# A change to a kernel

A Trainium2 kernel in raw Bass. Each change is traced through the code before it is run; then its result is given, and at the end why.

## The inputs

From the reference program:

~~~python
kernel_name = 'mk_perceiver_d1_seqx_r4_77a807'
~~~

The reference program's inputs, by name, type and shape:

~~~text
x: float32 [64, 32, 256]
ctx_768: float32 [64, 257, 192]
mask_1x1xSxS2_bk0: bool [1, 1, 32, 257]
L0_xattn_ln_gamma: float32 [256]
L0_xattn_ln_beta: float32 [256]
L0_xattn_Wq: float32 [256, 1024]
L0_xattn_Wkv: float32 [192, 2048]
L0_xattn_Wo: float32 [1024, 256]
L0_xattn_bo: float32 [256]
L0_attn_ln_gamma: float32 [256]
L0_attn_ln_beta: float32 [256]
L0_attn_W_qkv: float32 [256, 768]
L0_attn_b_qkv: float32 [768]
L0_attn_W_proj: float32 [256, 256]
L0_attn_b_proj: float32 [256]
L0_ffn_W_r: float32 [256, 256]
L0_ffn_W_k: float32 [256, 256]
L0_ffn_W_v: float32 [256, 256]
L0_ffn_mu_r: float32 [256]
L0_ffn_mu_k: float32 [256]
~~~

## The kernel

This version passes the check below. Parts that the changes do not touch are left out, as marked.

~~~python
from contextlib import ExitStack
import concourse.bass as bass
from concourse import mybir
ALU = mybir.AluOpType
ACT = mybir.ActivationFunctionType
AX = mybir.AxisListType
F32 = mybir.dt.float32
F32R = mybir.dt.float32r
I32 = mybir.dt.int32
U8 = mybir.dt.uint8
P = 128
NB, NQ, DM = 64, 32, 256
NK, DC = 257, 192
NKF = 256
NH, DH = 16, 64
SH, SD = 16, 16
GB = 8
NG = NB // GB
TOK = GB * NQ
XT_TILES = TOK // P
HT = 4
NT = NH // HT
NPAIR = NH // 2
NCTX = 4
EPS = 1e-5
BIG = 3.0e38
MASKED = 1.0e30
# ... lines 28 to 50 stand in the diff
    with ExitStack() as es:
        def sb(name, shape, dt=F32):
# ... lines 53 to 69 left out
        G1, B1, G2, B2, MUR, MUK, MUR1, MUK1 = range(8)
# ... lines 71 to 77 left out
        headm = sb("headm", [P, 8])
# ... lines 79 to 81 left out
        left_h = sb("left_h", [P, 2, NB], F32R)
        left_l = sb("left_l", [P, 2, NB], F32R)
        leftr = sb("leftr", [P, 2, 16, GB])
        cx_in = [sb(f"cx_in{r}", [P, 2, 256]) for r in range(NCTX)]
        cT_h = [sb(f"cT_h{r}", [P, 2, NK + 1], F32R) for r in range(2)]
        cT_l = [sb(f"cT_l{r}", [P, 2, NK + 1], F32R) for r in range(2)]
# ... lines 88 to 95 left out
        prT = sb("prT", [P, 2, NH * NQ])
# ... lines 97 to 101 left out
        xn = sb("xn", [P, 2, DM])
# ... lines 103 to 105 left out
        x1 = sb("x1", [P, 2, DM])
        x2 = x1
        hn = sb("hn", [P, 2, DM])
        hT = sb("hT", [P, 2, TOK])
        q2T = sb("q2T", [P, 2, TOK])
        kT2 = hn
        kM = sb("kM", [P, 2, 8, P])
# ... lines 113 to 121 left out
        st = sb("st", [P, 3, 2, 6])
        mv = sb("mv", [P, 3, 2, 2])
        lw = sb("lw", [P, 3, 4, 2])
        li = sb("li", [P, 3, 2], I32)
        stage = acm[:].rearrange("p h t -> p (h t)")
# ... lines 127 to 136 left out
        probT, ac_main, ac_tail, aux, pre, post = (psum(n) for n in ("probT", "ac_main", "ac_tail", "aux", "pre", "post"))
# ... lines 138 to 143 left out
        x_in, xres_in, stored = sem("x_in"), sem("xres_in"), sem("stored")
        ctx_loaded = [sem(f"ctx_loaded{r}") for r in range(NCTX)]
        left_ready, col_ready = sem("left_ready"), sem("col_ready")
        aux_full, aux_free = sem("aux_full"), sem("aux_free")
        pre_full, pre_free = sem("pre_full"), sem("pre_free")
        post_full, post_free = sem("post_full"), sem("post_free")
        qk_full, qk_upper, qk_split, ctx_upper, kM_ready = (sem(n) for n in ("qk_full", "qk_upper", "qk_split", "ctx_upper", "kM_ready"))
        scores_done, scores_masked, exp_done = sem("scores_done"), sem("scores_masked"), sem("exp_done")
        recip_done, probs_ready, lastp_ready = sem("recip_done"), sem("probs_ready"), sem("lastp_ready")
        probT_full, probT_copied = sem("probT_full"), sem("probT_copied")
        ac_done, acm_copied, act_copied = sem("ac_done"), sem("acm_copied"), sem("act_copied")
        ln_link = [sem(f"ln_link{n}") for n in range(3)]
        ln_ready = [sem(f"ln_ready{n}") for n in range(3)]
# ... lines 157 to 165 left out
        def after(eng, s, value):
            if isinstance(value, int) and value <= 0:
                return
            eng.wait_ge(s, value)
        def alone(eng):
            eng.sem_inc(waits_passed)
        def nth(jobs, name, g):
            return g * len(jobs) + jobs.index(name) + 1
        def groups(eng, group):
            group(0, True, False)
            group(1, True, True)
# ... lines 177 to 190 stand in the diff
        N_WEIGHTS, N_STAGED, N_SMALL, N_SETUP, N_ZEROED = 7, 7, 9, 9, 5
        @block.sync
        def _(sp):
            def load_ctx(b, slot):
                rows = ctx_in[bass.ds(b, 1), 0:NKF, :].rearrange("o (k p) c -> p (o k) c", p=P)
# ... lines 196 to 199 left out
            sp.dma_start(xn[:], token_rows(x_rows, 0)).then_inc(x_in, 16)
            sp.dma_start(wk_main, Wkv[0:P, 0:NH * DH]).then_inc(staged_in, 16)
            sp.dma_start(wk_tail, Wkv[P:DC, 0:NH * DH]).then_inc(staged_in, 16)
            sp.dma_start(left_in[:, 0:DC], ctx_in[:, NKF, :]).then_inc(staged_in, 16)
            sp.dma_start(left_in[:, DC:256], ctx_in[:, NKF, P:DC]).then_inc(staged_in, 16)
# ... lines 205 to 245 left out
            sp.wait_ge(stored, 16 * NG)
        @block.gpsimd
        def _(pool):
# ... lines 249 to 255 left out
            for r in range(2):
                pool.memset(cT_h[r][:, :, NK].bitcast(F32), 0.0)
                last = pool.memset(cT_l[r][:, :, NK].bitcast(F32), 0.0)
# ... lines 259 to 269 stand in the diff
                for t in (2 * half, 2 * half + 1):
                    p = pr[j % 2][:, t, :]
                    last = pool.tensor_scalar(p, p, rsum[:, j % 2, t:t + 1], poison[:, 0:1], ALU.mult, ALU.mult)
                last.then_inc(probs_ready, 1)
                if half == 1:
                    if j == 0:
                        after(pool, aux_full, g * len(AUX))
                    pool.wait_ge(probs_ready, 2 * (g * GB + j) + 2)
                    alone(pool)
                    pool.tensor_copy(lastp[:, :, j], pr[j % 2][:, :, NKF]).then_inc(lastp_ready, 1)
            def job(name, g):
                if name == "XB":
                    pool.wait_ge(xres_in, 16 * (g + 1))
# ... lines 283 to 302 stand in the diff
            def group(g, has_pre, has_post):
# ... lines 304 to 330 stand in the diff
            pe.wait_ge(staged_in, 16 * N_STAGED)
            pe.transpose(banks[0][:, 0:NB], left_in[:, 0:P], ident[0:NB, 0:NB])
# ... lines 333 to 354 left out
            def pre_job(name, g):
                after(pe, pre_free, nth(PRE, name, g) - 1)
                if name == "XT":
                    after(pe, qk_split, g * len(QK))
                if name == "XT":
                    pe.wait_ge(ln_ready[0], g + 1)
                    last = transposes(pre, xn)
                else:
                    n = int(name[1])
                    for i in range(2):
                        for k in range(2):
                            last = pe.matmul(pre[:, i * TOK:(i + 1) * TOK], wq[:, k, (2 * n + i) * P:(2 * n + i + 1) * P],
                                             xnT[:, k, :], start=(k == 0), stop=(k == 1))
                last.then_inc(pre_full, 1)
# ... lines 369 to 417 left out
            def prob_transposes(g, j, half):
                n = 2 * (g * GB + j) + half
                pe.wait_ge(probs_ready, n + 1)
                after(pe, probT_copied, n)
                for m in range(2):
                    for i in range(2):
                        last = pe.transpose(probT[:, m * 256 + i * P:m * 256 + (i + 1) * P],
                                            pr[j % 2][:, 2 * half + i, m * P:(m + 1) * P], ident[:])
                last.then_inc(probT_full, 1)
            def weigh(g, j):
                pe.wait_ge(probT_copied, 2 * (g * GB + j) + 2)
                after(pe, acm_copied, g * GB + j)
                after(pe, act_copied, g * GB + j)
                c = cx_in[j % NCTX]
                for m in range(2):
                    pe.matmul(ac_main[:], c[:, m, 0:P], prT[:, m, :], start=(m == 0), stop=(m == 1))
                    by_pair = prT[:, m, :].rearrange("p (n r q) -> p n r q", r=2, q=NQ)
                    for r in range(2):
                        last = pe.matmul(ac_tail[r * 64:r * 64 + 64, 0:TOK], c[:, m, P:DC], by_pair[:, :, r, :],
                                         start=(m == 0), stop=(m == 1))
                last.then_inc(ac_done, 1)
            def post_job(name, g):
                if name not in POST:
# ... lines 441 to 447 stand in the diff
                        pe.wait_ge(acm_copied, (g + 1) * GB)
                        pe.wait_ge(act_copied, (g + 1) * GB)
                        pe.wait_ge(aux_free, (g + 1) * len(AUX))
                    for i in range(2):
                        p, half = 2 * n + i, slice(i * TOK, (i + 1) * TOK)
                        for r in range(2):
                            pe.matmul(post[r * 64:r * 64 + 64, half], wvn[:, (2 * p + r) * DH:(2 * p + r + 1) * DH],
# ... lines 455 to 521 left out
                elif name == "FV":
                    pe.wait_ge(ka_ready, g + 1)
                    for a in range(2):
                        for k in range(2):
# ... lines 526 to 567 stand in the diff
        @block.scalar
        def _(act):
            act.wait_ge(setup_full, 1)
            act.activation(left[:].rearrange("p k b -> p (k b)"), banks[0][:, 0:2 * NB], ACT.Copy)
            act.activation(left_h[:].rearrange("p k b -> p (k b)"), banks[0][:, 0:2 * NB], ACT.Copy).then_inc(left_upper, 1)
            for n, w in enumerate((wrT, wkT, wvT)):
                act.wait_ge(setup_full, 6 + n)
                act.activation(w[:].rearrange("p k d -> p (k d)"), banks[5 + n][:], ACT.Copy).then_inc(setup_copied, 1)
            act.wait_ge(small_in, 16 * N_SMALL)
            def pre_job(name, g):
                act.wait_ge(pre_full, nth(PRE, name, g))
                if name == "XT":
                    for k in range(2):
                        last = act.activation(xnT[:, k, :], pre[:, k * TOK:(k + 1) * TOK], ACT.Identity,
                                              bias=cols[:, B1, k:k + 1], scale=cols[:, G1, k:k + 1])
                else:
                    n = int(name[1])
                    last = act.activation(qT[:, 2 * n:2 * n + 2, :].rearrange("p n t -> p (n t)"), pre[:], ACT.Copy)
                last.then_inc(pre_free, 1)
            def qk_copy(n, g):
                act.wait_ge(qk_full, g * len(QK) + n + 1)
                kind, p = QK[n]
                src = qk_bank[n % 3][:].rearrange("p (i b q) -> p b i q", i=2, q=NQ)
                if kind == "main":
                    dst = qk_h[:, :, 2 * p * NQ:(2 * p + 2) * NQ].rearrange("p b (i q) -> p b i q", q=NQ)
                    act.activation(dst, src, ACT.Copy).then_inc(qk_upper, 1)
                else:
                    for r in range(2):
                        rows = slice(r * 64, r * 64 + 64)
# ... lines 597 to 606 stand in the diff
                    after(act, probT_full, 2 * (g * GB + j - 1))
# ... lines 608 to 630 stand in the diff
                if name[:2] == "OT":
                    n = int(name[2])
                    last = act.activation(qT[:, 2 * n:2 * n + 2, :].rearrange("p n t -> p (n t)"), post[:], ACT.Copy)
                elif name == "T2":
                    for k in range(2):
                        last = act.activation(hT[:, k, :], post[:, k * TOK:(k + 1) * TOK], ACT.Identity,
                                              bias=cols[:, B2, k:k + 1], scale=cols[:, G2, k:k + 1])
# ... lines 638 to 647 left out
                elif name == "T4":
                    for k in range(2):
                        last = act.activation(cvT[:, k, :], post[:, k * TOK:(k + 1) * TOK], ACT.Identity, bias=bcol[:, 4 + k:5 + k])
                elif name == "T3":
                    last = act.activation(x3T[:, :, :, 1:NQ + 1], post[:].rearrange("p (k b q) -> p k b q", k=2, q=NQ), ACT.Copy)
                elif name == "FK":
# ... lines 654 to 691 stand in the diff
            dve.wait_ge(ident_made, 2)
            dve.tensor_reduce(headm[:], ident[:].rearrange("p (h d) -> p h d", d=16), AX.X, ALU.add).then_inc(consts_made, 1)
            dve.tensor_reduce(seqm[:], ident[0:NQ, 0:NQ].rearrange("p (t b) -> p b t", b=GB), AX.X, ALU.add).then_inc(consts_made, 1)
            dve.tensor_reduce(leftm[:], ident[:].rearrange("p (r t b) -> p t r b", r=4, b=GB), AX.X, ALU.add).then_inc(consts_made, 1)
            dve.wait_ge(mask_in, 64)
            dve.tensor_reduce(poison[:, 1:2], mraw[:], AX.X, ALU.max).then_inc(consts_made, 1)
            dve.tensor_scalar(mbias[:], mraw[:], -MASKED, MASKED, ALU.mult, ALU.add).then_inc(consts_made, 1)
# ... lines 699 to 701 left out
            dve.tensor_tensor(poison[:, 0:1], poison[:, 0:1], poison[:, 1:2], ALU.mult).then_inc(setup_copied, 1)
            dve.wait_ge(left_upper, 1)
            dve.tensor_tensor(left_l[:].rearrange("p k b -> p (k b)"), banks[0][:, 0:2 * NB],
                              left_h[:].rearrange("p k b -> p (k b)"), ALU.subtract).then_inc(setup_copied, 1)
            dve.wait_ge(zeroed, 2)
            for n in range(4):
                dve.wait_ge(setup_full, 2 + n)
                src = banks[1 + n][:, 0:2 * DC].rearrange("p (i c) -> p i c", i=2)
                for r in range(2):
                    half = slice(r * 64, r * 64 + 64)
                    dst = nwk[half].rearrange("p (n r) c -> p n r c", r=2)[:, 2 * n:2 * n + 2, r, :]
# ... lines 713 to 745 stand in the diff
                src = qk_bank[n % 3][:].rearrange("p (i b q) -> p b i q", i=2, q=NQ)
                if kind == "main":
                    upper, dst = (t[:, :, 2 * p * NQ:(2 * p + 2) * NQ].rearrange("p b (i q) -> p b i q", q=NQ) for t in (qk_h, qk_l))
                    dve.tensor_tensor(dst, src, upper, ALU.subtract).then_inc(qk_split, 1)
                else:
                    heads = qk_t[:, :, 2 * p * NQ:(2 * p + 4) * NQ].rearrange("p b (i r q) -> p b i r q", r=2, q=NQ)
                    for r in range(2):
# ... lines 753 to 762 stand in the diff
                after(dve, exp_done, n - 1)
                alone(dve)
                dve.tensor_tensor_reduce(sm[:, t % 2, :], score[t % 2][:, 0:NK], mbias[:], DH ** -0.5, BIG,
                                         ALU.add, ALU.min, nmx[:, j % 2, t:t + 1]).then_inc(scores_masked, 1)
            def reciprocals(g, j, half):
# ... lines 768 to 777 stand in the diff
                                ac_tail[:, 0:TOK].rearrange("p (n q) -> p n q", q=NQ)).then_inc(act_copied, 1)
            def aux_job(name, g):
                if name[:2] == "LV":
                    n = int(name[2])
                    dve.wait_ge(aux_full, nth(AUX, name, g))
                    keep = leftm[:, 2 * n:2 * n + 2].rearrange("p t r -> p (t r)").unsqueeze(2).broadcast_to([P, 8, DH])
                    dve.tensor_tensor(lv[:, 8 * n:8 * n + 8, :], aux[:].rearrange("p (h d) -> p h d", d=DH), keep,
                                      ALU.mult).then_inc(aux_free, 1)
                elif name == "LT":
                    dve.wait_ge(aux_full, nth(AUX, name, g))
                    for r in range(4):
                        own = aux[0:NQ, r * NQ:(r + 1) * NQ].unsqueeze(1).broadcast_to([NQ, GB, NQ])
                        last = dve.tensor_tensor(spread[r * NQ:(r + 1) * NQ], own,
# ... lines 791 to 797 stand in the diff
                elif name in ("WO0", "WO1"):
                    a = int(name[2])
                    dve.wait_ge(post_full, nth(POST, name, g))
# ... lines 801 to 818 stand in the diff
                    rows = post[:].rearrange("p (h k) -> p h k", k=NQ)
                    dve.tensor_reduce(smx[:, a, :], rows, AX.X, ALU.max).then_inc(smx_ready, 1)
                    dve.wait_ge(smx_ready, 2 * g + a + 1)
                    dve.tensor_tensor(sc[:, a], rows, smx[:, a, :].unsqueeze(2).broadcast_to([P, SH, NQ]),
                                      ALU.subtract).then_inc(post_free, 1)
                elif name[:2] == "SM":
                    a = int(name[2])
                    dve.wait_ge(sexp_done, 2 * g + a + 1)
                    dve.tensor_reduce(ssm[:, a, :], sc[:, a], AX.X, ALU.add).then_inc(ssum_done, 1)
# ... lines 828 to 831 left out
                elif name == "VR":
                    dve.wait_ge(post_full, nth(POST, name, g))
# ... lines 834 to 837 left out
                    last.then_inc(post_free, 1)
                elif name == "PJ":
                    dve.wait_ge(post_full, nth(POST, name, g))
# ... lines 841 to 855 stand in the diff
                            last = dve.scalar_tensor_tensor(out=mix[:, 2 * s + k, :].rearrange("p (b q) -> p b q", q=NQ),
                                                            in0=x3T[:, k, :, 1:NQ + 1], scalar=cols[:, mu, k:k + 1],
                                                            in1=mixt[:, 2 * s + k, :].rearrange("p (b q) -> p b q", q=NQ),
                                                            op0=ALU.mult, op1=ALU.add)
                    last.then_inc(mixed, 1)
                elif name == "FR":
                    dve.wait_ge(post_full, nth(POST, name, g))
                    after(dve, y_ready, g)
                    dve.tensor_scalar(er.rearrange("p a c -> p (a c)"), post[:], EXP_MAX, None, ALU.max).then_inc(post_free, 1)
                elif name == "SG":
                    dve.wait_ge(er_exp, g + 1)
                    dve.tensor_scalar(er, er, 1.0, None, ALU.add).then_inc(er_one, 1)
                    dve.wait_ge(er_one, g + 1)
                    dve.reciprocal(er, er).then_inc(r_ready, 1)
                elif name == "FV":
                    dve.wait_ge(post_full, nth(POST, name, g))
# ... lines 872 to 924 stand in the diff
_OUTS = [((NB, NQ, DM), "float32")]
def kernel(**inputs):
# ... lines 927 to 932 left out
    for name in _INS:
        a = _np.ascontiguousarray(inputs[name])
        arrays[f"in_{name}_dram"] = a
        args.append(nc.dram_tensor(f"in_{name}_dram", a.shape, _mybir.dt.from_np(a.dtype), kind="ExternalInput").ap())
    for i, (shape, dtype) in enumerate(_OUTS):
        dt = _mybir.dt.from_np(_np.dtype(dtype))
        args.append(nc.dram_tensor(f"out_{i}_dram", shape, dt, kind="ExternalOutput").ap())
# ... lines 940 to 942 left out
~~~

## The check

Each version is built for the chip and then run in the instruction-level simulator with its race detector on. The run must end, and the outputs must be finite and agree with the reference within bounds. A version can fail by a data race, a semaphore race, a deadlock, NaN or inf, wrong values, a read of memory that it has not written, or a refusal by the build. The simulator fills memory that was never written with NaN and refuses most reads of bytes that still belong to an earlier tile.

## Change 1, to the kernel above

~~~diff
--- before.py
+++ after.py
@@ -28,23 +28,30 @@
 EXP_MAX = -87.0
 RSQRT_SEED = float(0x5F3759DF)
 NEWTON = 3
-AUX = [f"CT{j}" for j in range(GB)] + ["LV0", "LV1", "LT"]
 QK = [job for p in range(0, NPAIR, 2) for job in (("main", p), ("main", p + 1), ("tail", p))]
-PRE = ["XT", "Q0", "Q1", "Q2", "Q3"]
-POST = ["OT0", "OT1", "OT2", "OT3", "WO0", "WO1", "T2", "QT", "KT", "VR", "SC0", "SC1",
-        "PT0", "PT1", "PV", "T4", "PJ", "T3", "FR", "FK", "FV"]
-GAPS = [
-    [["XB", "OT0"], [], ["OT1"], [], ["OT2"], [], ["OT3"], []],
-    [["WO0"], [], [], ["WO1"], [], ["LN1"], [], []],
-    [["T2"], [], ["XT"], [], ["QT"], ["Q0"], [], ["KT"]],
-    [["KM0"], ["VR"], [], ["SC0"], ["Q1", "KM1"], [], ["SC1"], ["SM0"]],
-    [["SM1"], ["Q2"], [], ["PT0"], [], ["PT1"], [], ["PV"]],
-    [[], ["Q3"], ["T4"], [], ["PJ"], [], [], []],
-    [["T3"], ["MIX"], [], [], ["FR"], ["LV0"], ["FK"], []],
-    [["LV1"], ["SG"], [], ["FV"], [], [], [], []],
+STEPS = [
+    "CT XB OT0 S0 A0 R1 N1 P0 OT1 S1 A1 S2 R0 OT2 P1 A2 N0 S3 OT3 A3 AC A4".split(),
+    "CT WO0 S0 R1 N1 P0 S1 WO1 S2 R0 P1 B0 N0 S3 B1 AC B2".split(),
+    "CT B3 B4 S0 R1 T2 N1 P0 XT S1 S2 R0 QT P1 N0 X1 Q0 S3 AC KT".split(),
+    "CT KM0 S0 R1 VR N1 P0 KM1 S1 SC0 S2 E0 R0 Q1 P1 KM2 N0 S3 KM3 SC1 AC SM0 E1 W0".split(),
+    "CT SM1 W1 S0 R1 Q2 N1 P0 S1 PT0 S2 R0 P1 PT1 N0 S3 AC PV".split(),
+    "CT S0 R1 Q3 N1 P0 T4 S1 S2 R0 PJ P1 C0 N0 S3 C1 AC C2".split(),
+    "CT C3 C4 T3 S0 R1 M0 N1 P0 M1 S1 S2 R0 FR P1 LV0 N0 EZ S3 FK KA AC".split(),
+    "LV1 S0 R1 SG N1 P0 S1 FV YO S2 R0 P1 N0 S3 AC".split(),
+    "R1 N1 K0 P0 K1 K2 P1 K3 K4 K5 AC K6 LT K7 CT K8 K9 K10 K11".split(),
 ]
-TILE_AT = {1: 0, 3: 1, 4: 2, 6: 3}
-HALF_AT = {2: 0, 5: 1}
+FLOW = [name for step in STEPS for name in step]
+AUX = ["CT0"]
+for j, step in enumerate(STEPS[:GB]):
+    AUX += [f"CT{j + 1}" if name == "CT" else name for name in step if name in ("CT", "LV0", "LV1")]
+AUX.append("LT")
+PRE = [name for name in FLOW if name in ("XT", "Q0", "Q1", "Q2", "Q3")]
+POST = [name for name in FLOW if name in (
+    "OT0", "OT1", "OT2", "OT3", "WO0", "WO1", "T2", "QT", "KT", "VR", "SC0", "SC1", "PT0", "PT1", "PV", "T4",
+    "PJ", "T3", "FR", "FK", "FV")]
+FOR_PRE = PRE + ["A0", "A1", "A2", "A3", "A4"] + [f"K{n}" for n in range(len(QK))]
+CORE = ("CT", "S0", "S1", "S2", "S3", "R0", "R1", "N0", "N1", "P0", "P1", "AC", "LV0", "LV1", "LT")
+ON_DVE = ("OT1", "OT3", "P0")
 LN_LINKS = 5 + 3 * NEWTON
 def perceiver_layer(nc, x, ctx_in, mask, g1, be1, Wq, Wkv, Wo, bo, g2, be2, Wqkv, bqkv, Wproj, bproj,
                     Wr, Wk, Wv, mur, muk, out):
@@ -177,14 +184,24 @@
             with eng.Fori(2, NG - 1) as g:
                 group(g, True, True)
             group(NG - 1, False, True)
-        def jobs_at(j, piece, has_pre, has_post):
-            for name in GAPS[j][piece]:
-                if name in PRE or name == "LN1":
-                    if has_pre:
-                        yield name
-                elif name in AUX:
-                    yield name
-                elif has_post:
+        def group_jobs(g, has_pre, has_post):
+            for j, step in enumerate(STEPS):
+                for name in step:
+                    if name in CORE:
+                        if not (j == 0 and name in ("R1", "N1", "P0", "P1", "AC")) and not (j == GB and name == "CT" and not has_pre):
+                            yield j, name, g
+                    elif name in FOR_PRE:
+                        if has_pre:
+                            yield j, name, g + 1
+                    elif has_post:
+                        yield j, name, g - 1
+        def next_sequence(g, j):
+            return g * GB + j + 1 if j < GB else (g + 1) * GB
+        def next_context(g, j):
+            return (f"CT{j + 1}", g) if j < GB - 1 else ("CT0", g + 1)
+        def closing_jobs():
+            for name in FLOW:
+                if name not in CORE and name not in FOR_PRE:
                     yield name
         es.enter_context(nc.allow_non_contiguous_dma(reason="per-channel vectors, one element to a partition"))
         block = es.enter_context(nc.Block())
@@ -259,11 +276,12 @@
             last.then_inc(zeroed, 1)
             pool.memset(vb[:], 0.0).then_inc(zeroed, 1)
             pool.memset(x3T[:, :, :, 0], 0.0).then_inc(zeroed, 1)
-            def columns(g, j):
-                after(pool, scores_done, g * GB * NT + (j - 1) * NT)
+            def columns(b, name):
+                after(pool, scores_done, (b - 1) * NT)
                 alone(pool)
-                pool.tensor_copy(cT_h[j % 2][:, :, NKF], left_h[:, :, bass.ds(g * GB + j, 1)].rearrange("p k o -> p (k o)"))
-                pool.tensor_copy(cT_l[j % 2][:, :, NKF], left_l[:, :, bass.ds(g * GB + j, 1)].rearrange("p k o -> p (k o)")).then_inc(col_ready, 1)
+                r = int(name[2]) % 2
+                pool.tensor_copy(cT_h[r][:, :, NKF], left_h[:, :, bass.ds(b, 1)].rearrange("p k o -> p (k o)"))
+                pool.tensor_copy(cT_l[r][:, :, NKF], left_l[:, :, bass.ds(b, 1)].rearrange("p k o -> p (k o)")).then_inc(col_ready, 1)
             def normalise(g, j, half):
                 pool.wait_ge(recip_done, 2 * (g * GB + j) + half + 1)
                 alone(pool)
@@ -283,20 +301,20 @@
                     for a in range(2):
                         last = pool.tensor_tensor(xb[:, a, :], xb[:, a, :], bo_row[:], ALU.add)
                     last.then_inc(xb_ready, 1)
-                elif name == "T2":
+                elif name == "X1":
                     pool.wait_ge(post_free, nth(POST, "WO1", g))
                     for a in range(2):
                         last = pool.tensor_tensor(xb[:, a, :], x1[:, a, :], bp_row[:], ALU.add)
                     last.then_inc(x1b_ready, 1)
-                elif name in ("SM0", "SM1"):
-                    a = int(name[2])
+                elif name in ("W0", "W1"):
+                    a = int(name[1])
                     pool.wait_ge(srecip_done, 2 * g + a + 1)
                     pool.tensor_tensor(sc[:, a], sc[:, a], rs2[:, a, :].unsqueeze(2).broadcast_to([P, SH, NQ]),
                                        ALU.mult).then_inc(p2_ready, 1)
-                elif name == "FK":
+                elif name == "KA":
                     pool.wait_ge(post_free, nth(POST, "FK", g))
                     pool.tensor_tensor(ka, kr, kr, ALU.mult).then_inc(ka_ready, 1)
-                elif name == "FV":
+                elif name == "YO":
                     pool.wait_ge(post_free, nth(POST, "FV", g))
                     after(pool, stored, 16 * g)
                     pool.tensor_tensor(yo[:], er, x2[:], ALU.add).then_inc(y_ready, 1)
@@ -304,27 +322,21 @@
                 after(pool, aux_full, g * len(AUX))
                 alone(pool)
                 pool.tensor_copy(leftr[:], left[:, :, bass.ds(g * GB, GB)].unsqueeze(2).broadcast_to([P, 2, 16, GB])).then_inc(left_ready, 1)
-                columns(g, 0)
-                for j in range(GB):
-                    for piece in range(8):
-                        if piece == 0 and j < GB - 1:
-                            columns(g, j + 1)
-                        if piece == 2 and j > 0:
-                            normalise(g, j - 1, 1)
-                        if piece == 5:
-                            normalise(g, j, 0)
-                        for name in jobs_at(j, piece, has_pre, has_post):
-                            job(name, g - 1)
-                normalise(g, GB - 1, 1)
+                for j, name, own in group_jobs(g, has_pre, has_post):
+                    if name == "CT":
+                        columns(next_sequence(g, j), next_context(g, j)[0])
+                    elif name in ("N0", "N1"):
+                        half = int(name[1])
+                        normalise(g, j - half, half)
+                    else:
+                        job(name, own)
             pool.wait_ge(setup_copied, N_SETUP)
             pool.wait_ge(consts_made, 7)
             pool.wait_ge(weights_in, 16 * N_WEIGHTS)
+            columns(0, "CT0")
             groups(pool, group)
-            for j in range(GB):
-                for piece in range(8):
-                    for name in jobs_at(j, piece, False, True):
-                        if name not in AUX:
-                            job(name, NG - 1)
+            for name in closing_jobs():
+                job(name, NG - 1)
         @block.tensor
         def _(pe):
             pe.wait_ge(ident_made, 2)
@@ -441,7 +453,7 @@
                     return
                 after(pe, post_free, nth(POST, name, g) - 1)
                 if name[:2] == "SC":
-                    pe.wait_ge(kM_ready, 2 * g + int(name[2]) + 1)
+                    pe.wait_ge(kM_ready, 4 * g + 2 * int(name[2]) + 2)
                 if name[:2] == "OT":
                     n = int(name[2])
                     if n == 0:
@@ -526,42 +538,29 @@
                             last = pe.matmul(post[:, a * DM:(a + 1) * DM], ka[:, k, a * P:(a + 1) * P], wvT[:, k, :],
                                              start=(k == 0), stop=(k == 1))
                 last.then_inc(post_full, 1)
-            def job(name, g):
-                if name in PRE:
-                    pre_job(name, g + 1)
-                elif name in AUX:
-                    aux_job(name, g)
-                else:
-                    post_job(name, g - 1)
             def group(g, has_pre, has_post):
-                aux_job("CT0", g)
-                for j in range(GB):
-                    for piece in range(8):
-                        if piece == 0 and j < GB - 1:
-                            aux_job(f"CT{j + 1}", g)
-                        elif piece in TILE_AT:
-                            scores(g, j, TILE_AT[piece])
-                        elif piece in HALF_AT and j > 0:
-                            prob_transposes(g, j - 1, HALF_AT[piece])
-                        elif piece == 7 and j > 0:
-                            weigh(g, j - 1)
-                        for name in jobs_at(j, piece, has_pre, has_post):
-                            job(name, g)
-                for n in range(len(QK)):
-                    if n == 1:
-                        prob_transposes(g, GB - 1, 0)
-                    if n == 3:
-                        prob_transposes(g, GB - 1, 1)
-                    if n == 6:
-                        weigh(g, GB - 1)
-                    if n == 7:
-                        aux_job("LT", g)
-                    if has_pre:
-                        qk_job(n, g + 1)
+                for j, name, own in group_jobs(g, has_pre, has_post):
+                    if name == "CT":
+                        aux_job(*next_context(g, j))
+                    elif name in ("LV0", "LV1", "LT"):
+                        aux_job(name, g)
+                    elif name in ("S0", "S1", "S2", "S3"):
+                        scores(g, j, int(name[1]))
+                    elif name in ("P0", "P1"):
+                        prob_transposes(g, j - 1, int(name[1]))
+                    elif name == "AC":
+                        weigh(g, j - 1)
+                    elif name in PRE:
+                        pre_job(name, own)
+                    elif name[0] == "K" and name in FOR_PRE:
+                        qk_job(int(name[1:]), own)
+                    else:
+                        post_job(name, own)
             for name in PRE:
                 pre_job(name, 0)
             for n in range(len(QK)):
                 qk_job(n, 0)
+            aux_job("CT0", 0)
             groups(pe, group)
             for name in POST:
                 post_job(name, NG - 1)
@@ -597,10 +596,11 @@
                         dst = qk_t[rows, :, 2 * p * NQ:(2 * p + 4) * NQ].rearrange("p b (i r q) -> p b i r q", r=2, q=NQ)[:, :, :, r]
                         last = act.activation(dst, src[rows], ACT.Copy)
                     last.then_inc(qk_upper, 1)
-            def context(g, j):
-                act.wait_ge(aux_full, nth(AUX, f"CT{j}", g))
-                after(act, scores_done, g * GB * NT + (j - 1) * NT)
-                act.activation(cT_h[j % 2][:, :, 0:NKF], aux[:].rearrange("p (k m) -> p k m", k=2), ACT.Copy).then_inc(ctx_upper, 1)
+            def context(b, name, g):
+                act.wait_ge(aux_full, nth(AUX, name, g))
+                after(act, scores_done, (b - 1) * NT)
+                r = int(name[2]) % 2
+                act.activation(cT_h[r][:, :, 0:NKF], aux[:].rearrange("p (k m) -> p k m", k=2), ACT.Copy).then_inc(ctx_upper, 1)
             def exponent(g, j, t):
                 act.wait_ge(scores_masked, g * GB * NT + j * NT + t + 1)
                 if t == 0:
@@ -608,23 +608,26 @@
                     after(act, lastp_ready, g * GB + j - 1)
                 act.activation(pr[j % 2][:, t, :], sm[:, t % 2, :], ACT.Exp, bias=nmx[:, j % 2, t:t + 1], scale=-1.0,
                                accum_out=ssum[:, j % 2, t:t + 1]).then_inc(exp_done, 1)
-            def prob_copy(g, j):
-                act.wait_ge(probT_full, 2 * (g * GB + j) + 2)
-                act.activation(prT[:, :, 256:512], probT[:].rearrange("p (m c) -> p m c", m=2), ACT.Copy).then_inc(probT_copied, 1)
+            def prob_copy(g, j, half):
+                act.wait_ge(probT_full, 2 * (g * GB + j) + half + 1)
+                if half == 0:
+                    after(act, ac_done, g * GB + j)
+                act.activation(prT[:, :, half * 256:(half + 1) * 256], probT[:].rearrange("p (m c) -> p m c", m=2),
+                               ACT.Copy).then_inc(probT_copied, 1)
             def weighed(g, j):
                 act.wait_ge(ac_done, g * GB + j + 1)
                 act.activation(acm[:, :, j * NQ:(j + 1) * NQ], ac_main[:].rearrange("p (h q) -> p h q", q=NQ),
                                ACT.Copy).then_inc(acm_copied, 1)
             def post_job(name, g):
-                if name not in ("OT0", "OT2", "T2", "QT", "KT", "SC0", "SC1", "PT0", "PT1", "PV", "T4", "T3", "FK", "FR"):
+                if name in ON_DVE or name not in ("OT0", "OT1", "OT2", "OT3", "T2", "QT", "KT", "E0", "E1", "PT0", "PT1", "PV", "T4", "T3", "FK", "EZ"):
                     return
-                if name[:2] == "SC":
-                    a = int(name[2])
-                    act.wait_ge(post_free, nth(POST, name, g))
+                if name in ("E0", "E1"):
+                    a = int(name[1])
+                    act.wait_ge(post_free, nth(POST, f"SC{a}", g))
                     act.activation(sc[:, a], sc[:, a], ACT.Exp, scale=float(SD) ** -0.5).then_inc(sexp_done, 1)
                     return
-                if name == "FR":
-                    act.wait_ge(post_free, nth(POST, name, g))
+                if name == "EZ":
+                    act.wait_ge(post_free, nth(POST, "FR", g))
                     act.activation(er, er, ACT.Exp, scale=-1.0).then_inc(er_exp, 1)
                     return
                 act.wait_ge(post_full, nth(POST, name, g))
@@ -654,38 +657,30 @@
                     after(act, ka_ready, g)
                     last = act.activation(kr.rearrange("p k t -> p (k t)"), post[:], ACT.Relu)
                 last.then_inc(post_free, 1)
-            def job(name, g):
-                if name in PRE:
-                    pre_job(name, g + 1)
-                elif name not in AUX:
-                    post_job(name, g - 1)
             def group(g, has_pre, has_post):
-                context(g, 0)
-                for j in range(GB):
-                    for piece in range(8):
-                        if piece == 0 and j < GB - 1:
-                            context(g, j + 1)
-                        elif piece in TILE_AT:
-                            exponent(g, j, TILE_AT[piece])
-                        elif piece == 5 and j > 0:
-                            prob_copy(g, j - 1)
-                        elif piece == 7 and j > 0:
-                            weighed(g, j - 1)
-                        for name in jobs_at(j, piece, has_pre, has_post):
-                            job(name, g)
-                for n in range(len(QK)):
-                    if n == 3:
-                        prob_copy(g, GB - 1)
-                    if n == 6:
-                        weighed(g, GB - 1)
-                    if has_pre:
-                        qk_copy(n, g + 1)
+                for j, name, own in group_jobs(g, has_pre, has_post):
+                    if name == "CT":
+                        context(next_sequence(g, j), *next_context(g, j))
+                    elif name in ("S0", "S1", "S2", "S3"):
+                        exponent(g, j, int(name[1]))
+                    elif name in ("P0", "P1"):
+                        if name not in ON_DVE:
+                            prob_copy(g, j - 1, int(name[1]))
+                    elif name == "AC":
+                        weighed(g, j - 1)
+                    elif name in PRE:
+                        pre_job(name, own)
+                    elif name[0] == "K" and name in FOR_PRE:
+                        qk_copy(int(name[1:]), own)
+                    elif name not in CORE:
+                        post_job(name, own)
             for name in PRE:
                 pre_job(name, 0)
             for n in range(len(QK)):
                 qk_copy(n, 0)
+            context(0, "CT0", 0)
             groups(act, group)
-            for name in POST:
+            for name in closing_jobs():
                 post_job(name, NG - 1)
         @block.vector
         def _(dve):
@@ -713,33 +708,42 @@
                     dve.tensor_scalar(dst, src[half, :, 0:P], -1.0, None, ALU.mult)
                     last = dve.tensor_scalar(nwkt[half, 2 * n:2 * n + 2, r * 64:r * 64 + 64], src[half, :, P:DC], -1.0, None, ALU.mult)
                 last.then_inc(setup_copied, 1)
-            def layer_norm(n, g, src, dst, scale, shift):
-                links = [0]
-                def link(ins):
-                    links[0] += 1
-                    ins.then_inc(ln_link[n], 1)
-                    dve.wait_ge(ln_link[n], g * LN_LINKS + links[0])
+            def layer_norm(n, stage, g, src, dst, scale, shift):
+                def linked(i):
+                    dve.wait_ge(ln_link[n], g * LN_LINKS + i)
                 w, y, q = lw[:, n, 0, :], lw[:, n, 1, :], lw[:, n, 2, :]
-                dve.bn_stats(st[:, n, 0, :], src[:, 0, :])
-                link(dve.bn_stats(st[:, n, 1, :], src[:, 1, :]))
-                alone(dve)
-                dve.bn_aggr(mv[:, n, 0, :], st[:, n, 0, :])
-                link(dve.bn_aggr(mv[:, n, 1, :], st[:, n, 1, :]))
-                link(dve.tensor_scalar(w, mv[:, n, :, 1], scale, shift, ALU.mult, ALU.add))
-                link(dve.tensor_scalar(li[:, n, :], w.bitcast(I32), 1, None, ALU.logical_shift_right))
-                link(dve.tensor_scalar(y.bitcast(I32), li[:, n, :], -1.0, RSQRT_SEED, ALU.mult, ALU.add))
-                for _ in range(NEWTON):
-                    link(dve.tensor_tensor(q, y, y, ALU.mult))
-                    link(dve.scalar_tensor_tensor(out=q, in0=q, scalar=-0.5, in1=w, op0=ALU.mult, op1=ALU.mult))
-                    link(dve.scalar_tensor_tensor(out=y, in0=q, scalar=1.5, in1=y, op0=ALU.add, op1=ALU.mult))
-                assert links[0] == LN_LINKS
-                for a in range(2):
-                    last = dve.tensor_scalar(dst[:, a, :], src[:, a, :], mv[:, n, a, 0:1], y[:, a:a + 1],
-                                             ALU.subtract, ALU.mult)
-                last.then_inc(ln_ready[n], 1)
-            def norm_input(g):
-                dve.wait_ge(x_in, 16 * (g + 1))
-                layer_norm(0, g, xn, xn, 1.0 + EPS, EPS * EPS)
+                if stage == 0:
+                    dve.bn_stats(st[:, n, 0, :], src[:, 0, :])
+                    dve.bn_stats(st[:, n, 1, :], src[:, 1, :]).then_inc(ln_link[n], 1)
+                    linked(1)
+                    alone(dve)
+                    dve.bn_aggr(mv[:, n, 0, :], st[:, n, 0, :])
+                    dve.bn_aggr(mv[:, n, 1, :], st[:, n, 1, :]).then_inc(ln_link[n], 1)
+                elif stage < 4:
+                    if stage == 1:
+                        linked(2)
+                        dve.tensor_scalar(w, mv[:, n, :, 1], scale, shift, ALU.mult, ALU.add).then_inc(ln_link[n], 1)
+                        linked(3)
+                        dve.tensor_scalar(li[:, n, :], w.bitcast(I32), 1, None, ALU.logical_shift_right).then_inc(ln_link[n], 1)
+                        linked(4)
+                        dve.tensor_scalar(y.bitcast(I32), li[:, n, :], -1.0, RSQRT_SEED, ALU.mult, ALU.add).then_inc(ln_link[n], 1)
+                    i = 5 + 3 * (stage - 1)
+                    linked(i)
+                    dve.tensor_tensor(q, y, y, ALU.mult).then_inc(ln_link[n], 1)
+                    linked(i + 1)
+                    dve.scalar_tensor_tensor(out=q, in0=q, scalar=-0.5, in1=w, op0=ALU.mult, op1=ALU.mult).then_inc(ln_link[n], 1)
+                    linked(i + 2)
+                    dve.scalar_tensor_tensor(out=y, in0=q, scalar=1.5, in1=y, op0=ALU.add, op1=ALU.mult).then_inc(ln_link[n], 1)
+                else:
+                    linked(LN_LINKS)
+                    for a in range(2):
+                        last = dve.tensor_scalar(dst[:, a, :], src[:, a, :], mv[:, n, a, 0:1], y[:, a:a + 1],
+                                                 ALU.subtract, ALU.mult)
+                    last.then_inc(ln_ready[n], 1)
+            def norm_input(stage, g):
+                if stage == 0:
+                    dve.wait_ge(x_in, 16 * (g + 1))
+                layer_norm(0, stage, g, xn, xn, 1.0 + EPS, EPS * EPS)
             def qk_lower(n, g):
                 dve.wait_ge(qk_upper, g * len(QK) + n + 1)
                 kind, p = QK[n]
@@ -753,10 +757,11 @@
                         own, other = slice(r * 64, r * 64 + 64), slice(64 - r * 64, 128 - r * 64)
                         last = dve.tensor_tensor(heads[other, :, :, r], src[own], heads[own, :, :, r], ALU.subtract)
                     last.then_inc(qk_split, 1)
-            def ctx_lower(g, j):
-                dve.wait_ge(ctx_upper, g * GB + j + 1)
-                dve.tensor_tensor(cT_l[j % 2][:, :, 0:NKF], aux[:].rearrange("p (k m) -> p k m", k=2),
-                                  cT_h[j % 2][:, :, 0:NKF], ALU.subtract).then_inc(aux_free, 1)
+            def ctx_lower(b, name, g):
+                dve.wait_ge(ctx_upper, b + 1)
+                r = int(name[2]) % 2
+                dve.tensor_tensor(cT_l[r][:, :, 0:NKF], aux[:].rearrange("p (k m) -> p k m", k=2),
+                                  cT_h[r][:, :, 0:NKF], ALU.subtract).then_inc(aux_free, 1)
             def mask_scores(g, j, t):
                 n = g * GB * NT + j * NT + t
                 dve.wait_ge(scores_done, n + 1)
@@ -768,10 +773,11 @@
                 dve.wait_ge(exp_done, g * GB * NT + j * NT + 2 * half + 2)
                 s = slice(2 * half, 2 * half + 2)
                 dve.reciprocal(rsum[:, j % 2, s], ssum[:, j % 2, s]).then_inc(recip_done, 1)
-            def prob_copy(g, j):
-                dve.wait_ge(probT_full, 2 * (g * GB + j) + 1)
-                after(dve, ac_done, g * GB + j)
-                dve.tensor_copy(prT[:, :, 0:256], probT[:].rearrange("p (m c) -> p m c", m=2)).then_inc(probT_copied, 1)
+            def prob_copy(g, j, half):
+                dve.wait_ge(probT_full, 2 * (g * GB + j) + half + 1)
+                if half == 0:
+                    after(dve, ac_done, g * GB + j)
+                dve.tensor_copy(prT[:, :, half * 256:(half + 1) * 256], probT[:].rearrange("p (m c) -> p m c", m=2)).then_inc(probT_copied, 1)
             def weighed(g, j):
                 dve.wait_ge(ac_done, g * GB + j + 1)
                 dve.tensor_copy(act_[:, :, j * NQ:(j + 1) * NQ],
@@ -791,7 +797,7 @@
                                                  seqm[:].unsqueeze(2).broadcast_to([NQ, GB, NQ]), ALU.mult)
                     last.then_inc(aux_free, 1)
             def post_job(name, g):
-                if name in ("OT1", "OT3"):
+                if name[:2] == "OT" and name in ON_DVE:
                     n = int(name[2])
                     dve.wait_ge(post_full, nth(POST, name, g))
                     dve.tensor_copy(qT[:, 2 * n:2 * n + 2, :].rearrange("p n t -> p (n t)"), post[:]).then_inc(post_free, 1)
@@ -801,18 +807,18 @@
                     dve.wait_ge(xb_ready, g + 1)
                     after(dve, y_ready, g)
                     dve.tensor_tensor(x1[:, a, :], post[:, 0:DM], xb[:, a, :], ALU.add).then_inc(post_free, 1)
-                    if a == 1:
-                        dve.wait_ge(post_free, nth(POST, name, g))
-                        layer_norm(1, g, x1, hn, 1.0 + EPS, EPS * EPS)
+                elif name[0] == "B":
+                    if name == "B0":
+                        dve.wait_ge(post_free, nth(POST, "WO1", g))
+                    layer_norm(1, int(name[1]), g, x1, hn, 1.0 + EPS, EPS * EPS)
                 elif name[:2] == "KM":
-                    a = int(name[2])
-                    dve.wait_ge(post_free, nth(POST, "KT", g))
-                    if a == 1:
+                    a, c = divmod(int(name[2]), 2)
+                    if name == "KM0":
+                        dve.wait_ge(post_free, nth(POST, "KT", g))
+                    if name == "KM2":
                         dve.wait_ge(post_full, nth(POST, "SC0", g))
-                    for c in range(2):
-                        last = dve.tensor_tensor(kM[:, c], kT2[:, c, a * P:(a + 1) * P].unsqueeze(1).broadcast_to([P, 8, P]),
-                                                 headm[:].unsqueeze(2).broadcast_to([P, 8, P]), ALU.mult)
-                    last.then_inc(kM_ready, 1)
+                    dve.tensor_tensor(kM[:, c], kT2[:, c, a * P:(a + 1) * P].unsqueeze(1).broadcast_to([P, 8, P]),
+                                      headm[:].unsqueeze(2).broadcast_to([P, 8, P]), ALU.mult).then_inc(kM_ready, 1)
                 elif name[:2] == "SC":
                     a = int(name[2])
                     dve.wait_ge(post_full, nth(POST, name, g))
@@ -841,15 +847,18 @@
                     dve.wait_ge(x1b_ready, g + 1)
                     dve.tensor_tensor(x2[:].rearrange("p a c -> p (a c)"), post[:], xb[:].rearrange("p a c -> p (a c)"),
                                       ALU.add).then_inc(post_free, 1)
-                    dve.wait_ge(post_free, nth(POST, name, g))
-                    layer_norm(2, g, x2, hn, 1.0, EPS)
-                elif name == "MIX":
+                elif name[0] == "C":
+                    if name == "C0":
+                        dve.wait_ge(post_free, nth(POST, "PJ", g))
+                    layer_norm(2, int(name[1]), g, x2, hn, 1.0, EPS)
+                elif name == "M0":
                     dve.wait_ge(post_free, nth(POST, "T3", g))
                     for s, (mu, mu1) in enumerate(((MUR, MUR1), (MUK, MUK1))):
                         for k in range(2):
                             last = dve.tensor_scalar(mixt[:, 2 * s + k, :].rearrange("p (b q) -> p b q", q=NQ),
                                                      x3T[:, k, :, 0:NQ], cols[:, mu1, k:k + 1], None, ALU.mult)
                     last.then_inc(half_mixed, 1)
+                elif name == "M1":
                     dve.wait_ge(half_mixed, g + 1)
                     for s, (mu, mu1) in enumerate(((MUR, MUR1), (MUK, MUK1))):
                         for k in range(2):
@@ -872,53 +881,40 @@
                     dve.wait_ge(r_ready, g + 1)
                     dve.tensor_tensor(er.rearrange("p a c -> p (a c)"), post[:], er.rearrange("p a c -> p (a c)"),
                                       ALU.mult).then_inc(post_free, 1)
-            def job(name, g):
-                if name == "LN1":
-                    norm_input(g + 1)
-                elif name in AUX:
-                    aux_job(name, g)
-                elif name not in PRE:
-                    post_job(name, g - 1)
             def group(g, has_pre, has_post):
-                ctx_lower(g, 0)
-                for j in range(GB):
-                    for piece in range(8):
-                        if piece == 0 and j < GB - 1:
-                            ctx_lower(g, j + 1)
-                        if piece in TILE_AT:
-                            mask_scores(g, j, TILE_AT[piece])
-                        elif piece == 2 and j > 0:
-                            prob_copy(g, j - 1)
-                        elif piece == 7 and j > 0:
-                            weighed(g, j - 1)
-                        if piece == 1 and j > 0:
-                            reciprocals(g, j - 1, 1)
-                        if piece == 4:
-                            reciprocals(g, j, 0)
-                        for name in jobs_at(j, piece, has_pre, has_post):
-                            job(name, g)
-                reciprocals(g, GB - 1, 1)
-                for n in range(len(QK)):
-                    if n == 1:
-                        prob_copy(g, GB - 1)
-                    if n == 6:
-                        weighed(g, GB - 1)
-                    if n == 7:
-                        aux_job("LT", g)
-                    if has_pre:
-                        qk_lower(n, g + 1)
+                for j, name, own in group_jobs(g, has_pre, has_post):
+                    if name == "CT":
+                        ctx_lower(next_sequence(g, j), *next_context(g, j))
+                    elif name in ("S0", "S1", "S2", "S3"):
+                        mask_scores(g, j, int(name[1]))
+                    elif name in ("R0", "R1"):
+                        half = int(name[1])
+                        reciprocals(g, j - half, half)
+                    elif name in ("P0", "P1"):
+                        if name in ON_DVE:
+                            prob_copy(g, j - 1, int(name[1]))
+                    elif name == "AC":
+                        weighed(g, j - 1)
+                    elif name in ("LV0", "LV1", "LT"):
+                        aux_job(name, g)
+                    elif name in FOR_PRE:
+                        if name[0] == "A":
+                            norm_input(int(name[1]), own)
+                        elif name[0] == "K":
+                            qk_lower(int(name[1:]), own)
+                    elif name not in CORE:
+                        post_job(name, own)
             dve.wait_ge(small_in, 16 * N_SMALL)
             dve.tensor_scalar(cols[:, MUR1:MUK1 + 1, :], cols[:, MUR:MUK + 1, :], -1.0, 1.0, ALU.mult, ALU.add).then_inc(consts_made, 1)
             dve.wait_ge(consts_made, 7)
-            norm_input(0)
+            for stage in range(5):
+                norm_input(stage, 0)
             for n in range(len(QK)):
                 qk_lower(n, 0)
+            ctx_lower(0, "CT0", 0)
             groups(dve, group)
-            for j in range(GB):
-                for piece in range(8):
-                    for name in jobs_at(j, piece, False, True):
-                        if name not in AUX:
-                            post_job(name, NG - 1)
+            for name in closing_jobs():
+                post_job(name, NG - 1)
 _INS = ["x", "ctx_768", "mask_1x1xSxS2_bk0", "L0_xattn_ln_gamma", "L0_xattn_ln_beta", "L0_xattn_Wq", "L0_xattn_Wkv",
         "L0_xattn_Wo", "L0_xattn_bo", "L0_attn_ln_gamma", "L0_attn_ln_beta", "L0_attn_W_qkv", "L0_attn_b_qkv",
         "L0_attn_W_proj", "L0_attn_b_proj", "L0_ffn_W_r", "L0_ffn_W_k", "L0_ffn_W_v", "L0_ffn_mu_r", "L0_ffn_mu_k"]
~~~

### Trace

1. The hunks, in order.
   - Constants: `GAPS`, `TILE_AT` and `HALF_AT` become `STEPS` with nine lists. `AUX`, `PRE` and `POST` are derived from it, and `FOR_PRE`, `CORE` and `ON_DVE` are new.
   - Helpers: `group_jobs`, `next_sequence`, `next_context` and `closing_jobs` are new.
   - Pool: `columns(b, name)` writes column NKF of `cT_h`/`cT_l`. Jobs are renamed X1, W0/W1, KA, YO.
   - PE: the SC wait on `kM_ready` changes, and the group body is new. CT0 of group g+1 moves between K7 and K8 (bank `aux`).
   - ACT: `context` and `prob_copy` take new arguments, E0/E1/EZ are split off, and the group body is new.
   - DVE: `layer_norm` is cut into five stages (`st`, `mv`, `lw`, `li`, `ln_link`). KM is cut into four, MIX into M0/M1, and LN into A, B and C. The group and closing loops are new.

2. Derived lists. `AUX` starts with CT0. Steps 0 to 6 each hold one CT, giving CT1 to CT7. Step 6 then adds LV0, step 7 adds LV1, and LT is appended. The length is 11, the old length in the old order. `PRE` comes out XT, Q0 to Q3. `POST` comes out OT0-3, WO0, WO1, T2, QT, KT, VR, SC0, SC1, PT0, PT1, PV, T4, PJ, T3, FR, FK, FV: 21 names in the old order. Every `nth` in unchanged lines keeps its number.

3. Name dispatch. Does "KA", "KM0" or "KT" fall into the K branch? All three `name[0] == "K"` tests stand with membership of `FOR_PRE`, whose K names are exactly K0..K11. On PE, A, N and R names reach `post_job` and return at `if name not in POST`. On ACT the name filter drops A and B names. On DVE, "CT" is taken before `name[0] == "C"`, and W0 is not in `("WO0", "WO1")`. No stray match.

4. Context numbering. Step j has b = g*8+j+1 and name CT{j+1}. Step 8 has b = (g+1)*8 with `("CT0", g+1)`. Step 7 has no CT, so each sequence is prepared once; sequence 0 comes from the prelude. The final group skips step 8's CT, so b reaches at most 56+7 = 63.
   - The old wait was `g*GB*NT + (j-1)*NT` for sequence j, which equals `(b-1)*NT`. For b = 8 it is 28: sequence 6, the last user of slot 0, has finished, while sequence 7 is in slot 1.
   - `ctx_lower` waits `ctx_upper` at b+1, the count after that ACT copy.

5. Could the early CT0 disturb LT's result in `aux`? PE and DVE both issue LT before that CT. LT is AUX number 11(g+1), and DVE frees it after writing `spread`. `context` then waits for `aux_full` at 11(g+1)+1. OT0 waits `aux_free` at 11(g+1), a threshold met by LT, and the later CT0 increment only raises it. PE's aux wait and the context load wait are in lines left out.
   - Pool's `leftr` copy at the next group start waits `aux_full` at g*11, met by LT. LT needs only work that Pool queued earlier, so no cycle appears.

6. LN links. Stage 0 makes 2 increments, stage 1 makes 3+3, and stages 2 and 3 make 3 each: 14 = 5+3*3. The waits are 1, then 2, 3, 4, then 5, 6, 7, then 8, 9, 10, then 11, 12, 13, then 14. Each follows the increment it names. The Trainium skill's Vector page warns that a same-engine read after write needs a semaphore; all such reads of `mv`, `w`, `li`, `y` and `q` have one, with stages 0 to 1 closed by `linked(2)`. Scratch is indexed by n, so interleaving cannot mix two norms.

7. LN data. A0 waits x_in at 16*(own+1), and the XT transposes wait `ln_ready[0]`. B0 waits `post_free` of WO1, so x1 is complete; X1 only reads it. C0 waits PJ.
   - `hn` is also `kT2`. B4 writes it in step 2. Earlier readers were T3's transposes, covered by M0's wait on T3. KT rewrites it after T2 in PE order. KM3 reads it in step 3, before C4 in step 6, and C4's `ln_link` wait, on later instructions of that engine, covers the read. The alias closes.
   - A0 comes earlier than LN1 did. The sync queue's xn load position is left out, so no cycle can be shown there.

8. kM. KM0 and KM1 bring `kM_ready` to 4g+2, the SC0 threshold 4g+0+2. KM2 waits `post_full` of SC0 before overwriting `kM[:,0]`. KM3 follows on the same queue, and SC1 waits 4g+4. KM0 of the next group follows DVE's own wait on SC1. Good in the first, middle and last groups.

9. Softmax on 16 heads. SC0 writes `sc`, E0 waits `post_free` of SC0, SM0 waits `sexp_done`, and W0 waits `srecip_done`. The list order is SC0, E0, then SM0, W0; SC1 precedes E1, which precedes SM1, W1. No engine meets a consumer ahead of a producer it issues itself.

10. Probabilities. P0 for b: PE waits `probs_ready` 2b+1 and `probT_copied` 2b, and DVE waits `probT_full` 2b+1 and `ac_done` b. P1: PE waits 2b+2 and 2b+1, and ACT waits 2b+2. ACT's write of the upper half of `prT` is after weigh(b-1) through PE's wait on the DVE copy. AC follows P1 in every step.
    - Would R0(b) overwrite `rsum` under Pool's N0(b-2)? ACT's first exponent of b waits `lastp_ready` b-1, after Pool's N1(b-2), and R0 waits that exponent. Ordered.
    - At j = 0 the R1, N1, P0, P1 and AC entries are skipped; step 8 carries them for sequence 7.

11. Step 8. K0 P0 K1 K2 P1 K3 K4 K5 AC K6 LT K7 reproduces the old placement at n = 1, 3, 6, 7. Only K8..K11 now follow CT0. ACT and DVE use the same relative order, so a wait in CT0, those within CT0 and the context load wait apart, concerns LT or the scores of sequence 6, both earlier. Which banks `qk_bank` names is left out, but `aux` already carried LT among the K jobs.

12. Shared qT. OT writes it in step 0 and WO reads it in step 1. Q0 writes it in step 2 after a `pre_full` later than WO1 on PE. K jobs read it in step 8 on PE, ahead of the next OT jobs there, and the OT copies wait for `post_full`. Ordered.

13. Tail: M0 then M1 with `half_mixed`; FR, EZ, SG, FV with `er_exp` and `r_ready`; FK, KA, FV with `ka_ready`; then YO. `closing_jobs` keeps list order and drops CORE and FOR_PRE names, and PE uses `POST` in the same order. All producers precede consumers.

14. Weighing. No fault is found in the printed lines. Pool, PE, ACT and DVE walk one global list, and each printed wait points backwards in it. The riskiest new access is CT0 of the next group in `aux` and `cT_h[0]` during the K jobs. It is closed by LT's earlier place on PE and DVE and by `after(act, scores_done, (b - 1) * NT)`. What remains is the unseen sync order against the earlier A0. The forecast is a pass.

Verdict before the run: it passes the check (chance of passing: 86 in 100).

### Result

The version passed the check.

## Why change 1 passed

A near version deadlocked:

~~~text
DeadlockException: Deadlock detected!
simulate(): machine quiescent with 28 timeline(s) still parked — deadlock:
  core 0 I-1025: parked on SemWait { wait: SyncWait { sync_type: semaphore, id: 153, ant_name: Some("srecip_done"), wait_mode: sem_ge_imm, wait_value: Some(15), wait_reg: None }, receive_overhead_ns: 35 }
  core 0 I-308: parked on SemWait { wait: SyncWait { sync_type: semaphore, id: 161, ant_name: Some("y_ready"), wait_mode: sem_ge_imm, wait_value: Some(8), wait_reg: None }, receive_overhead_ns: 0 }
[cut]
~~~

From that version to this one:

~~~diff
--- before.py
+++ after.py
@@ -681,5 +681,5 @@
             context(0, "CT0", 0)
             groups(act, group)
-            for name in POST:
+            for name in closing_jobs():
                 post_job(name, NG - 1)
         @block.vector
~~~

The easiest place to break is the drain of the last group on the scalar engine. Change 1 moves the exponentials out of "SC0", "SC1" and "FR" into `E0`, `E1` and `EZ`. These names stand in `STEPS`, so `group_jobs` yields them, but `POST` holds only the names with a post-bank matmul. The last post pass, g = 7, runs outside `group_jobs`. `for name in closing_jobs():` keeps it right, since it walks `FLOW` and drops only `CORE` and `FOR_PRE` names.

The near version walked `POST` there. "SC0", "SC1" and "FR" then return at the name filter, and `E0`, `E1` and `EZ` never come up. `sexp_done` stays at 14, while `SM0` on the vector engine waits for 2*7+0+1 = 15, so it makes no fifteenth `srecip_done`. The message shows a wait for `srecip_done` at 15, likely Pool's `W0`: `2 * g + a + 1` with g = 7. Pool then never reaches `YO`, whose eighth increment the other parked wait, `y_ready` at 8, needs; that is likely the store on the sync queue, whose lines are left out. The deciding rule comes from the code: every job an engine owes must be in the list its closing loop walks.

On a chip. No chip run of this version is shown, and a pass in the simulator leaves that open.

The trace in hindsight. The forecast was right. Step 13 decided it: it states what `closing_jobs` keeps and that producers precede consumers in the tail. It does not say that `E0`, `E1` and `EZ` are missing from `POST`, the point on which the near version deadlocks; it and step 9 cover their order only. Steps 5, 7, 11 and 12 rested partly on left-out lines: the context load, the xn load, the readers of `hn`, the banks in `qk_bank` and the readers of `qT`. The pass settles, for the simulator, the doubt in step 14 about the sync order against the earlier `A0`: no deadlock and no race was reported.

To carry over. When a change splits jobs off under new names, check that each engine's closing loop outside the main schedule walks a list that contains those of the new names under which that engine owes a job. A shorter list that serves one engine's closing loop can omit increments that another engine owes.
